# A change to a kernel

A Trainium2 kernel in raw Bass. Each change is traced through the code before it is run; then its result is given, and at the end why.

## The inputs

From the reference program:

~~~python
kernel_name = 'mk_audio_tower_d1_tok_audfeat1024_r4_b60842'
~~~

The reference program's inputs, by name, type and shape:

~~~text
x: float32 [32, 256, 256]
L0_tok_W: float32 [512, 256]
L0_tok_b: float32 [256]
L0_attn_emb_weight: float32 [32, 16]
L0_attn_qkv_w: float32 [3072, 256]
L0_attn_o_w: float32 [256, 1024]
L0_ffn_w_gate: int32 [768, 256]
L0_ffn_w_up: int32 [768, 256]
L0_ffn_w_down: int32 [256, 768]
~~~

## The kernel

This version passes the check below. Parts that the changes do not touch are left out, as marked.

~~~python
import math
from contextlib import ExitStack
from functools import partial
import numpy as np
import concourse.bass as bass
from concourse import mybir
F32 = mybir.dt.float32
F32R = mybir.dt.float32r
I32 = mybir.dt.int32
ALU = mybir.AluOpType
ACT = mybir.ActivationFunctionType
P = 128
B, T, D = 32, 256, 256
S = T - 1
H, DH = 16, 64
PAIRS = H // 2
INNER = H * DH
F = 768
KD = D // P
MT = F // P
TT = T // P
BUCKETS, MAX_DISTANCE = 32, 128
EPS = 1e-5
W_SCALE = 1.0 / 127.0
Q_SCALE = DH ** -0.5
HIGHEST = 3.0e38
REL = 2 * T - 1
WINDOW = T + P
# ... lines 29 to 31 left out
def bucket_one_hot():
    half = BUCKETS // 2
    exact = half // 2
    coeff = (half - exact) / math.log(MAX_DISTANCE / exact)
    rel = np.arange(REL) - (T - 1)
    dist = np.abs(rel)
# ... lines 38 to 44 stand in the diff
                 w_down, out):
    r_dram = nc.dram_tensor("readout_rows", [B, D], F32, kind="Internal").ap()
    rel_dram = nc.dram_tensor("bias_rows", [H, REL + 1], F32, kind="Internal").ap()
    ctx = ExitStack()
    with ctx:
        def sb(name, shape, dt=F32, where=ctx):
            return where.enter_context(nc.sbuf_tensor(name, shape, dt))
        def sem(name):
            return ctx.enter_context(nc.semaphore(name))
        wqk = sb("wqk", [P, 2, KD, 2 * INNER], F32R)
        wv = sb("wv", [P, 2, KD, INNER], F32R)
        wo = sb("wo", [P, 2, PAIRS, D], F32R)
        wg = sb("wg", [P, 2, KD, F], F32R)
        wu = sb("wu", [P, 2, KD, F], F32R)
        wd = sb("wd", [P, 2, MT, D], F32R)
        bias = sb("bias", [P, H, WINDOW])
        w1 = sb("w1", [P, KD, D])
# ... lines 62 to 232 stand in the diff
        v = sb("v", [P, TT, PAIRS, 4 * DH], F32R)
# ... lines 234 to 242 stand in the diff
        stats = sb("stats", [P, 2, TT, 6])
        mean_var = sb("mean_var", [P, 2, TT, 2])
# ... lines 245 to 257 stand in the diff
        tok_mm = sem("tok_mm")
        pre_done = sem("pre_done")
        gelu_done = sem("gelu_done")
# ... lines 261 to 269 left out
        v_mm, v_hi, v_lo = sem("v_mm"), sem("v_hi"), sem("v_lo")
# ... lines 271 to 279 left out
        h1_done = sem("h1_done")
# ... lines 281 to 294 left out
        def gu_at(G, table):
            i, g = divmod(G, PAIRS)
            return (i - 1, table[g]) if 1 <= i < B and g in table else None
        def tanh_tile(batch, m):
# ... lines 299 to 337 stand in the diff
                                       ).then_inc(ln_eps[n], 1)
                    pool.wait_ge(ln_eps[n], count(1, batch))
                    pool.tensor_tensor(rstd[:, n, :], var_eps[:, n, :], minus_half[:], ALU.pow
                                       ).then_inc(ln_rstd[n], 1)
                def normalise_probs(batch, g):
                    pool.wait_ge(inv_done, count(PAIRS, batch, g))
                    for hh in range(2):
                        pr = prob[:, g % 2, hh, :, 0:S]
                        by = inv[:, g % 2, hh].rearrange("p (t a) -> p t a", a=1).broadcast_to([P, TT, S])
                        pool.tensor_tensor(pr, pr, by, ALU.mult).then_inc(prob_done, 1)
                def heads_split(batch, g):
                    pool.wait_ge(o_added, count(PAIRS, batch, g))
                    pool.sem_inc(passed, 1)
                    pool.tensor_copy(oT[:, g % 2, 0, :], heads[:]).then_inc(o_hi, 1)
                    pool.wait_ge(o_hi, count(PAIRS, batch, g))
                    pool.tensor_tensor(oT[:, g % 2, 1, :], heads[:],
                                       oT[:, g % 2, 0, :].bitcast(F32), ALU.subtract).then_inc(o_lo, 1)
                def gated_lo(batch, m):
                    pool.wait_ge(h_hi, count(MT, batch, m))
                    pool.tensor_tensor(hT[:, m, 1, :], gated[:, m % 2, :], hT[:, m, 0, :].bitcast(F32),
                                       ALU.subtract).then_inc(h_lo, 1)
                layer_norm(0, 0)
                def step(G, i, g, prev, nxt):
                    if pair(G - 1):
                        normalise_probs(*pair(G - 1))
                    if i > 0 and g == 3:
                        layer_norm(1, i - 1)
                    if nxt and g == 2:
                        layer_norm(0, i + 1)
                    if gu_at(G - 1, GU_EARLY):
                        gated_lo(*gu_at(G - 1, GU_EARLY))
                    if gu_at(G - 1, GU_LATE):
                        gated_lo(*gu_at(G - 1, GU_LATE))
                    if pair(G - 2):
                        heads_split(*pair(G - 2))
                run(step)
                for m in range(MT):
                    gated_lo(B - 1, m)
            @block.tensor
            def _(pe):
                def split_mm(dst, lhs, rhs, ks, start=True, stop=True, skip=False, parts=PARTS):
                    mm = None
                    n, last = 0, len(ks) * len(parts) - 1
                    for k in ks:
                        for a, b in parts:
                            mm = pe.matmul(dst, lhs(a, k), rhs(b, k), start=(start and n == 0),
                                           stop=(stop and n == last), skip_group_check=skip)
# ... lines 385 to 391 stand in the diff
                                           w1[:, k, :], start=(k == 0), stop=(k == KD - 1))
                    mm.then_inc(tok_mm, 1)
                def norm_transposed(n, batch):
                    pe.wait_ge(ln_done[n], count(1, batch))
                    for k in range(KD):
                        for t in range(TT):
                            mm = pe.transpose(ps[:, bank_f, k * T + t * P:k * T + (t + 1) * P],
                                              normed[:, t, k * P:(k + 1) * P], ident[:])
                    mm.then_inc(lnT_mm[n], 1)
# ... lines 401 to 406 stand in the diff
                                      lambda a, k: wqk[:, a, k, c:c + P], lambda b, k: xnT[:, b, k, :],
                                      range(KD))
# ... lines 409 to 414 stand in the diff
                def scores(batch, g):
                    pe.wait_ge(qk_lo, count(PAIRS, batch, g))
                    if batch * PAIRS + g > 0:
                        pe.wait_ge(biased, count(H, batch, 2 * g - 1))
# ... lines 419 to 426 left out
                def probs_transposed(batch, g):
                    for hh in range(2):
                        pe.wait_ge(prob_done, count(H, batch, 2 * g + hh))
# ... lines 430 to 434 left out
                def values_probs(batch, g):
                    if g % 4 == 0:
                        pe.wait_ge(v_lo, count(4, batch, g // 4 * 2 + 1))
                    for hh in range(2):
                        pe.wait_ge(pT_lo, count(H, batch, 2 * g + hh))
                        for b in range(2):
                            for k in range(TT):
                                mm = pe.matmul(ps[:, bank_a, hh * T:(hh + 1) * T],
                                               v[:, k, g, hh * P:(hh + 1) * P], pT[:, hh, b, k, :],
                                               start=(b == 0 and k == 0), stop=(b == 1 and k == 1))
# ... lines 445 to 450 stand in the diff
                                      lambda b, k: wo[:, b, k, :], [g],
                                      start=(g == 0 and t == 0), stop=(g == PAIRS - 1), skip=True)
                    if g == PAIRS - 1:
# ... lines 454 to 463 left out
                def down(batch, has_lo):
                    for m in range(MT):
                        pe.wait_ge(h_lo, count(MT, batch, m))
                        for t in range(TT):
                            mm = split_mm(ps[:, bank_f, t * D:(t + 1) * D],
                                          lambda a, k: hT[:, k, a, t * P:(t + 1) * P],
                                          lambda b, k: wd[:, b, k, :], [m],
# ... lines 471 to 476 stand in the diff
                            if i >= 2:
                                pe.wait_ge(gated_done, count(MT, i - 2, MT - 1))
                            values(i, 0)
                        if g == 1 and i >= 2:
                            if nxt:
                                pe.wait_ge(pre_done, count(1, i + 1))
                            elif i < B:
                                pe.wait_ge(v_lo, count(4, i, 0))
                            else:
                                pe.wait_ge(gated_done, count(MT, i - 2, MT - 1))
                            down(i - 2, has_lo)
                        if g == 3:
                            if i < B:
                                pe.wait_ge(v_lo, count(4, i, 2))
                                values(i, 3)
                        if g == 4 and prev:
                            pe.wait_ge(v_lo, count(4, i, 3))
                            norm_transposed(1, i - 1)
                        if g == 5 and prev:
                            pe.wait_ge(gated_done, count(MT, i - 1, 0))
                            gate_up(i - 1, 1, has_lo)
                        if g == 6 and nxt:
                            if prev:
                                pe.wait_ge(gated_done, count(MT, i - 1, 2))
                            else:
                                pe.wait_ge(v_lo, count(4, i, 3))
                            norm_transposed(0, i + 1)
                        if g == 7 and prev:
                            pe.wait_ge(gated_done, count(MT, i - 1, 3))
                            gate_up(i - 1, 4, has_lo)
                    def late():
                        if g == 0 and nxt:
                            pe.wait_ge(v_lo, count(4, i, 0))
                            tokens(i + 1)
                        if g == 1 and i < B:
                            if i >= 2:
                                pe.wait_ge(out_done, count(1, i - 2))
                            else:
                                pe.wait_ge(pre_done, count(1, i + 1))
                            values(i, 1)
                        if g == 2 and i < B:
                            pe.wait_ge(v_lo, count(4, i, 1))
# ... lines 519 to 524 stand in the diff
                        if g == 6 and prev:
                            if nxt:
                                pe.wait_ge(lnT_lo[0], count(1, i + 1))
                            else:
                                pe.wait_ge(gated_done, count(MT, i - 1, 2))
                            gate_up(i - 1, 3, has_lo)
                        if g == 7 and prev:
                            pe.wait_ge(gated_done, count(MT, i - 1, 4))
                            gate_up(i - 1, 5, has_lo)
                    if pair(G + 1):
                        pe.wait_ge(qk_lo, count(PAIRS, *pair(G)))
# ... lines 536 to 539 left out
                    if pair(G - 2):
                        if pair(G - 3):
                            pe.wait_ge(o_added, count(PAIRS, *pair(G - 3)))
                        values_probs(*pair(G - 2))
                    if pair(G - 3):
                        bb, gg = pair(G - 3)
                        if gg == 0 and bb > 0:
                            pe.wait_ge(h1_done, count(1, bb - 1))
# ... lines 548 to 551 left out
                def finish(has_lo):
                    pe.wait_ge(out_done, count(1, B - 2))
                    norm_transposed(1, B - 1)
# ... lines 555 to 574 stand in the diff
                def norm_hi(n, batch):
                    act.wait_ge(lnT_mm[n], count(1, batch))
                    dst = (xnT, hnT)[n]
                    act.activation(dst[:, 0].rearrange("p k n -> p (k n)"), ps[:, bank_f, :], ACT.Copy
                                   ).then_inc(lnT_hi[n], 1)
                def queries_keys_hi(batch, g):
                    act.wait_ge(qk_mm, count(PAIRS, batch, g))
                    act.activation(qk[:, g % 2, 0], ps[:, bank_qk, :], ACT.Copy).then_inc(qk_hi, 1)
                def values_hi(batch, n):
                    t, half = V_GROUP[n]
                    act.wait_ge(v_mm, count(4, batch, n))
                    dst = v[:, t, half * 4:half * 4 + 4, :].rearrange("p g (s d) -> p g s d", d=DH)
                    src = ps[:, bank_f, :].rearrange("p (g s d) -> p g s d", s=2, d=DH)
                    act.activation(dst[:, :, 0:4:3, :], src, ACT.Copy).then_inc(v_hi, 1)
                def exps(batch, g, hh):
                    act.wait_ge(biased, count(H, batch, 2 * g + hh))
                    for t in range(TT):
                        pr = prob[:, g % 2, hh, t, 0:S]
                        ex = act.activation(pr, pr, ACT.Exp, bias=neg_top[:, g % 2, hh, t:t + 1],
                                            scale=-1.0, accum_out=total[:, g % 2, hh, t:t + 1])
# ... lines 595 to 608 left out
                def gated_hi(batch, m):
                    act.wait_ge(gated_done, count(MT, batch, m))
                    act.activation(hT[:, m, 0, :], gated[:, m % 2, :], ACT.Copy).then_inc(h_hi, 1)
                def step(G, i, g, prev, nxt):
# ... lines 613 to 622 left out
                    if gu_at(G - 1, GU_EARLY):
                        gated_hi(*gu_at(G - 1, GU_EARLY))
                    if pair(G + 1):
# ... lines 626 to 631 stand in the diff
                        norm_hi(1, i - 1)
                    if gu_at(G, GU_EARLY):
                        tanh(*gu_at(G, GU_EARLY))
                    if g == 6 and nxt:
                        norm_hi(0, i + 1)
                    if pair(G):
                        exps(i, g, 0)
                    if pair(G - 2):
# ... lines 640 to 647 stand in the diff
                tanh(B - 1, 0)
                for m in range(MT):
                    if m + 1 < MT:
                        tanh(B - 1, m + 1)
# ... lines 652 to 659 stand in the diff
                    ins.then_inc(pre_done, 1)
                def layer_sums(n, batch, src, ready):
                    dve.wait_ge(ready, count(1, batch))
# ... lines 663 to 677 left out
                def norm_lo(n, batch):
                    dst = (xnT, hnT)[n]
# ... lines 680 to 683 left out
                def queries_keys_lo(batch, g):
                    dve.wait_ge(qk_hi, count(PAIRS, batch, g))
                    dve.tensor_tensor(qk[:, g % 2, 1], ps[:, bank_qk, :], qk[:, g % 2, 0].bitcast(F32),
                                      ALU.subtract).then_inc(qk_lo, 1)
                def values_lo(batch, n):
                    t, half = V_GROUP[n]
                    dve.wait_ge(v_hi, count(4, batch, n))
                    dst = v[:, t, half * 4:half * 4 + 4, :].rearrange("p g (s d) -> p g s d", d=DH)
# ... lines 692 to 706 stand in the diff
                    dve.wait_ge(pT_hi, count(H, batch, 2 * g + hh))
                    hi, lo = (pT[:, hh, a].rearrange("p k q -> p (k q)") for a in range(2))
                    dve.tensor_tensor(lo, ps[:, bank_t[hh], :], hi.bitcast(F32), ALU.subtract
                                      ).then_inc(pT_lo, 1)
                def inverse(batch, g):
                    dve.wait_ge(exp_done, count(H, batch, 2 * g + 1))
                    dve.reciprocal(inv[:, g % 2], total[:, g % 2]).then_inc(inv_done, 1)
                def heads_added(batch, g):
                    dve.wait_ge(o_moved, count(PAIRS, batch, g))
                    if batch * PAIRS + g > 0:
                        dve.wait_ge(o_lo, batch * PAIRS + g)
                    dve.tensor_tensor(heads[0:DH, :], ps[0:DH, bank_a, 0:T], moved[DH:P, 0:T],
                                      ALU.add)
                    dve.tensor_tensor(heads[DH:P, :], ps[DH:P, bank_a, T:2 * T], moved[0:DH, T:2 * T],
# ... lines 721 to 727 stand in the diff
                def gating(batch, m):
                    dve.wait_ge(tanh_done, count(MT, batch, m))
                    th = tanh_tile(batch, m)
                    dve.scalar_tensor_tensor(th, th, 1.0, ps[:, gu_bank(batch, m), 0:T],
                                             ALU.add, ALU.mult).then_inc(gate_done, 1)
                    dve.wait_ge(gate_done, count(MT, batch, m))
                    if m >= 2:
                        dve.wait_ge(h_lo, count(MT, batch, m - 2))
                    dve.tensor_tensor(gated[:, m % 2, :], th, ps[:, gu_bank(batch, m), T:2 * T], ALU.mult
                                      ).then_inc(gated_done, 1)
                def output(batch):
                    dve.wait_ge(dn_mm, count(1, batch))
                    flat = h1[:].rearrange("p t n -> p (t n)")
                    dve.scalar_tensor_tensor(flat, ps[:, bank_f, :], 0.5 * W_SCALE ** 3, flat,
                                             ALU.mult, ALU.add).then_inc(out_done, 1)
                def step(G, i, g, prev, nxt):
# ... lines 744 to 761 left out
                    else:
                        if pair(G + 1):
# ... lines 764 to 769 stand in the diff
                        layer_var(0, i + 1)
                    if g == 2 and i > 0:
# ... lines 772 to 784 left out
                    if g == 2 and i > 0:
                        layer_sums(1, i - 1, h1, h1_done)
                    if g == 4 and nxt:
# ... lines 788 to 798 stand in the diff
                for m in range(MT):
                    gating(B - 1, m)
# ... lines 801 to 831 left out
~~~

## The check

Each version is built for the chip and then run in the instruction-level simulator with its race detector on. The run must end, and the outputs must be finite and agree with the reference within bounds. A version can fail by a data race, a semaphore race, a deadlock, NaN or inf, wrong values, a read of memory that it has not written, or a refusal by the build. The simulator fills memory that was never written with NaN and refuses most reads of bytes that still belong to an earlier tile.

## Change 1, to the kernel above

~~~diff
--- before.py
+++ after.py
@@ -38,7 +38,7 @@
     far = np.log(np.maximum(dist, 1).astype(np.float32) / np.float32(exact)) * np.float32(coeff)
     far = np.minimum(exact + far.astype(np.int32), half - 1)
     bucket = np.where(rel > 0, half, 0) + np.where(dist < exact, dist, far)
-    return (bucket[None, :] == np.arange(BUCKETS)[:, None]).astype(np.float32)
+    return (bucket[None, ::-1] == np.arange(BUCKETS)[:, None]).astype(np.float32)
 def count(per_batch, batch, k=0):
     return batch * per_batch + (k + 1)
 def tower_kernel(nc, x_cols, readout, tok_w, tok_b, emb, one_hot, w_qk, w_v, w_o, w_gate, w_up,
@@ -62,171 +62,10 @@
         ident = sb("ident", [P, P])
         ffn_has_lo = sb("ffn_has_lo", [1, 1], I32)
         ps = ctx.enter_context(nc.psum_tensor("ps", [P, 8, 512], F32))
-        setup = ExitStack()
-        with setup:
-            CH = 512
-            NST = 4
-            staged = sb("staged", [P, NST, CH], F32, setup)
-            staged_i = sb("staged_i", [P, NST, CH], I32, setup)
-            flipped = sb("flipped", [P, H, WINDOW], F32, setup)
-            exchange = sb("exchange", [P, P], F32, setup)
-            rt = sb("rt", [P, KD, B], F32, setup)
-            w2 = sb("w2", [P, KD, D], F32, setup)
-            b_row = sb("b_row", [1, D], F32, setup)
-            ones_row = sb("ones_row", [1, B], F32, setup)
-            emb_sb = sb("emb_sb", [BUCKETS, H], F32, setup)
-            hot_sb = sb("hot_sb", [BUCKETS, REL], F32, setup)
-            rel_sb = sb("rel_sb", [H, REL + 1], F32, setup)
-            r_sb = sb("r_sb", [B, D], F32, setup)
-            lo_square = sb("lo_square", [P, CH], F32, setup)
-            ones_col = sb("ones_col", [P, 1], F32, setup)
-            pieces = []
-            def piece(src, dst, is_int, scale_of=lambda column: 1.0):
-                k_all, n_all = dst.shape[2], dst.shape[3]
-                src3 = src.rearrange("(k p) n -> p k n", p=P)
-                ks = max(1, CH // n_all)
-                for k in range(0, k_all, ks):
-                    for n in range(0, n_all, CH):
-                        w = min(CH, n_all - n)
-                        pieces.append((src3[:, k:k + ks, n:n + w], dst[:, 0, k:k + ks, n:n + w],
-                                       dst[:, 1, k:k + ks, n:n + w], is_int, ks, w,
-                                       scale_of(n)))
-            piece(w_qk, wqk, False, lambda column: -Q_SCALE if column < INNER else 1.0)
-            piece(w_v, wv, False)
-            piece(w_o, wo, False)
-            piece(w_gate, wg, True)
-            piece(w_up, wu, True)
-            piece(w_down, wd, True)
-            integer_pieces = [n for n, p in enumerate(pieces) if p[3]]
-            lo_sums = sb("lo_sums", [P, len(integer_pieces)], F32, setup)
-            lo_sum = sb("lo_sum", [1, 1], F32, setup)
-            def stage(n):
-                _, _, _, is_int, ks, w, _ = pieces[n]
-                t = staged_i if is_int else staged
-                return t[:, n % NST, 0:ks * w].rearrange("p (k n) -> p k n", k=ks)
-            small_in = sem("small_in")
-            w1_in = sem("w1_in")
-            piece_in = [sem(f"piece_in{s}") for s in range(NST)]
-            piece_hi = sem("piece_hi")
-            piece_lo = sem("piece_lo")
-            masks = sem("masks")
-            rel_mm = sem("rel_mm")
-            rel_out = sem("rel_out")
-            rel_stored = sem("rel_stored")
-            r_mm = sem("r_mm")
-            r_out = sem("r_out")
-            r_stored = sem("r_stored")
-            flipped_in = sem("flipped_in")
-            bias_mm = sem("bias_mm")
-            bias_out = sem("bias_out")
-            lo_summed = sem("lo_summed")
-            lo_mm = sem("lo_mm")
-            lo_reduced = sem("lo_reduced")
-            with nc.Block() as block:
-                @block.sync
-                def _(sp):
-                    sp.dma_start(hot_sb[:], one_hot).then_inc(small_in, 16)
-                    sp.dma_start(emb_sb[:], emb).then_inc(small_in, 16)
-                    sp.dma_start(rt[:], readout.rearrange("(k p) n -> p k n", p=P)).then_inc(small_in, 16)
-                    sp.dma_start(b_row[:], tok_b.rearrange("(a n) -> a n", a=1)).then_inc(small_in, 16)
-                    sp.dma_start(w2[:], tok_w[D:2 * D, :].rearrange("(k p) n -> p k n", p=P)
-                                 ).then_inc(small_in, 16)
-                    sp.dma_start(w1[:], tok_w[0:D, :].rearrange("(k p) n -> p k n", p=P)).then_inc(w1_in, 16)
-                    for n, (src, _, _, _, _, _, _) in enumerate(pieces):
-                        if n >= NST:
-                            sp.wait_ge(piece_lo, n - NST + 1)
-                        sp.dma_start(stage(n), src).then_inc(piece_in[n % NST], 16)
-                    sp.wait_ge(w1_in, 16)
-                @block.gpsimd
-                def _(pool):
-                    pool.memset(ident[:], 0.0).then_inc(masks, 1)
-                    pool.memset(exchange[:], 0.0).then_inc(masks, 1)
-                    pool.memset(ones_row[:], 1.0).then_inc(masks, 1)
-                    pool.memset(ones_col[:], 1.0).then_inc(masks, 1)
-                    pool.wait_ge(masks, 4)
-                    pool.affine_select(out=ident[:], in_=ident[:], compare_op=ALU.not_equal, fill=1.0,
-                                       base=0, pattern=[[-1, P]], channel_multiplier=1).then_inc(masks, 1)
-                    pool.affine_select(out=exchange[:], in_=exchange[:], compare_op=ALU.not_equal,
-                                       fill=1.0, base=-(P - 1), pattern=[[1, P]],
-                                       channel_multiplier=1).then_inc(masks, 1)
-                    pool.wait_ge(rel_out, 2)
-                    pool.dma_start(rel_dram, rel_sb[:]).then_inc(rel_stored, 16)
-                    pool.wait_ge(r_out, 1)
-                    pool.dma_start(r_dram, r_sb[:]).then_inc(r_stored, 16)
-                    pool.wait_ge(rel_stored, 16)
-                    window = bass.AP(tensor=rel_dram.tensor, offset=0,
-                                     ap=[[1, P], [REL + 1, H], [1, WINDOW]])
-                    pool.dma_start(flipped[:], window).then_inc(flipped_in, 16)
-                    pool.wait_ge(r_stored, 16)
-                @block.tensor
-                def _(pe):
-                    pe.wait_ge(small_in, 5 * 16)
-                    pe.wait_ge(masks, 6)
-                    pe.matmul(ps[0:H, 0, 0:REL], emb_sb[:], hot_sb[:], start=True, stop=True
-                              ).then_inc(rel_mm, 1)
-                    for k in range(KD):
-                        pe.matmul(ps[0:B, 1, 0:D], rt[:, k, :], w2[:, k, :], start=(k == 0), stop=False)
-                    pe.matmul(ps[0:B, 1, 0:D], ones_row[:], b_row[:], start=False, stop=True
-                              ).then_inc(r_mm, 1)
-                    pe.wait_ge(flipped_in, 16)
-                    for h in range(H):
-                        if h >= 4:
-                            pe.wait_ge(bias_out, h - 4 + 1)
-                        pe.matmul(ps[:, 2 + h % 4, 0:WINDOW], exchange[:], flipped[:, h, :],
-                                  start=True, stop=True).then_inc(bias_mm, 1)
-                    pe.wait_ge(lo_summed, len(integer_pieces))
-                    pe.matmul(ps[0:1, 6, 0:len(integer_pieces)], ones_col[:], lo_sums[:], start=True,
-                              stop=True).then_inc(lo_mm, 1)
-                @block.scalar
-                def _(act):
-                    def sum_lo(n):
-                        _, _, lo, _, ks, w, _ = pieces[n]
-                        j = integer_pieces.index(n)
-                        act.wait_ge(piece_lo, n + 1)
-                        if j > 0:
-                            act.wait_ge(lo_summed, j)
-                        scratch = lo_square[:, 0:ks * w].rearrange("p (k n) -> p k n", k=ks)
-                        act.activation(scratch, lo.bitcast(F32), ACT.Square,
-                                       accum_out=lo_sums[:, j:j + 1]).then_inc(lo_summed, 1)
-                    for n, (_, hi, _, _, _, _, scale) in enumerate(pieces):
-                        act.wait_ge(piece_in[n % NST], 16 * (n // NST + 1))
-                        act.activation(hi, stage(n), ACT.Copy, scale=scale).then_inc(piece_hi, 1)
-                        if n >= len(pieces) - H:
-                            h = n - (len(pieces) - H)
-                            act.wait_ge(bias_mm, h + 1)
-                            act.activation(bias[:, h, :], ps[:, 2 + h % 4, 0:WINDOW], ACT.Copy,
-                                           scale=-1.0).then_inc(bias_out, 1)
-                        if n - 1 in integer_pieces:
-                            sum_lo(n - 1)
-                    sum_lo(len(pieces) - 1)
-                @block.vector
-                def _(dve):
-                    dve.memset(rel_sb[:], 0.0).then_inc(rel_out, 1)
-                    dve.wait_ge(rel_mm, 1)
-                    dve.wait_ge(rel_out, 1)
-                    dve.tensor_copy(rel_sb[:, 0:REL], ps[0:H, 0, 0:REL]).then_inc(rel_out, 1)
-                    dve.wait_ge(r_mm, 1)
-                    dve.tensor_copy(r_sb[:], ps[0:B, 1, 0:D]).then_inc(r_out, 1)
-                    for n, (_, hi, lo, _, _, _, scale) in enumerate(pieces):
-                        dve.wait_ge(piece_hi, n + 1)
-                        if scale == 1.0:
-                            dve.tensor_tensor(lo, stage(n), hi.bitcast(F32), ALU.subtract
-                                              ).then_inc(piece_lo, 1)
-                        else:
-                            dve.scalar_tensor_tensor(lo, stage(n), scale, hi.bitcast(F32), ALU.mult,
-                                                     ALU.subtract).then_inc(piece_lo, 1)
-                    dve.wait_ge(lo_mm, 1)
-                    dve.tensor_reduce(lo_sum[:], ps[0:1, 6, 0:len(integer_pieces)], mybir.AxisListType.X,
-                                      ALU.max).then_inc(lo_reduced, 1)
-                    dve.wait_ge(lo_reduced, 1)
-                    dve.tensor_scalar(ffn_has_lo[:], lo_sum[:], 0.0, None, ALU.is_gt
-                                      ).then_inc(lo_reduced, 1)
         xt = sb("xt", [P, 3, KD, T])
         r_rows = sb("r_rows", [P, D])
-        h1 = sb("h1", [P, TT, D])
         normed = sb("normed", [P, TT, D])
         xnT = sb("xnT", [P, 2, KD, T], F32R)
-        hnT = sb("hnT", [P, 2, KD, T], F32R)
         qk = sb("qk", [P, 2, 2, 2 * T], F32R)
         prob = sb("prob", [P, 2, 2, TT, T])
         pT = sb("pT", [P, 2, 2, TT, T], F32R)
@@ -234,9 +73,6 @@
         moved = sb("moved", [P, 2 * T])
         heads = sb("heads", [P, T])
         oT = sb("oT", [P, 2, 2, T], F32R)
-        hT = sb("hT", [P, MT, 2, T], F32R)
-        tanh_g = sb("tanh_g", [P, T])
-        gated = sb("gated", [P, 2, T])
         neg_top = sb("neg_top", [P, 2, 2, TT])
         total = sb("total", [P, 2, 2, TT])
         inv = sb("inv", [P, 2, 2, TT])
@@ -245,13 +81,83 @@
         var_eps = sb("var_eps", [P, 2, TT])
         rstd = sb("rstd", [P, 2, TT])
         minus_half = sb("minus_half", [P, TT])
+        NST, CH = 5, 512
+        with ExitStack() as early:
+            w2 = sb("w2", [P, KD, D], F32, early)
+            hot_sb = sb("hot_sb", [BUCKETS, REL], F32, early)
+            rel_sb = sb("rel_sb", [H, REL], F32, early)
+            r_sb = sb("r_sb", [B, D], F32, early)
+            b_row = sb("b_row", [1, D], F32, early)
+            rt = sb("rt", [P, KD, B], F32, early)
+            emb_sb = sb("emb_sb", [BUCKETS, H], F32, early)
+            ones_row = sb("ones_row", [1, B], F32, early)
+            ones_col = sb("ones_col", [P, 1], F32, early)
+            table = sb("table", [1, 2], F32, early)
+            lo_sums = sb("lo_sums", [P, 16], F32, early)
+            lo_sum = sb("lo_sum", [1, 1], F32, early)
+            lo_square = sb("lo_square", [P, CH], F32, early)
+            staged = sb("staged", [P, NST, CH], F32, early)
+        h1 = sb("h1", [P, TT, D])
+        hnT = sb("hnT", [P, 2, KD, T], F32R)
+        tanh_g = sb("tanh_g", [P, T])
+        gated = sb("gated", [P, 2, T])
+        hT = sb("hT", [P, MT, 2, T], F32R)
         bank_s = (0, 1)
         bank_t = (2, 3)
         bank_qk, bank_a, bank_o, bank_f = 4, 5, 6, 7
         V_GROUP = ((1, 0), (0, 0), (0, 1), (1, 1))
         V_EARLY, V_LATE = {0: 0, 3: 3}, {1: 1, 2: 2}
         GU_EARLY, GU_LATE = {5: 1, 7: 4}, {4: 0, 5: 2, 6: 3, 7: 5}
-        x_in = sem("x_in")
+        pieces = []
+        def piece(src, dst, is_int, scale, k, ks, n, w):
+            src3 = src.rearrange("(k p) n -> p k n", p=P)
+            pieces.append((src3[:, k:k + ks, n:n + w], dst[:, 0, k:k + ks, n:n + w],
+                           dst[:, 1, k:k + ks, n:n + w], is_int, ks, w, scale))
+        def rows(src, dst, is_int, scale, columns, w=CH):
+            for n in columns:
+                for k in range(KD):
+                    piece(src, dst, is_int, scale, k, 1, n, w)
+        rows(w_qk, wqk, False, -Q_SCALE, (0,))
+        rows(w_qk, wqk, False, 1.0, (INNER,))
+        rows(w_v, wv, False, 1.0, (0,))
+        rows(w_qk, wqk, False, -Q_SCALE, (CH,))
+        rows(w_qk, wqk, False, 1.0, (INNER + CH,))
+        rows(w_v, wv, False, 1.0, (CH,))
+        for k in range(0, PAIRS, 2):
+            piece(w_o, wo, False, 1.0, k, 2, 0, D)
+        for src, dst in ((w_gate, wg), (w_up, wu)):
+            rows(src, dst, True, 1.0, (0,))
+            rows(src, dst, True, 1.0, (CH,), F - CH)
+        for k in range(0, MT, 2):
+            piece(w_down, wd, True, 1.0, k, 2, 0, D)
+        QK_FIRST, V_FIRST, QK_ALL, V_ALL = 4, 6, 10, 12
+        integer_pieces = [n for n, p in enumerate(pieces) if p[3]]
+        PIECES_AT = {0: (6, 7, 8), 1: (9, 10, 11), 2: (12, 13, 14), 3: (15, 16), 4: (17, 18),
+                     5: (19, 20), 6: (21, 22), 7: (23, 24), 8: (25,), 9: (26,)}
+        def stage(n):
+            _, _, _, is_int, ks, w, _ = pieces[n]
+            s = staged[:, n % NST, 0:ks * w].rearrange("p (k n) -> p k n", k=ks)
+            return s.bitcast(I32) if is_int else s
+        w1_in = sem("w1_in")
+        hot_in = sem("hot_in")
+        r_in = sem("r_in")
+        piece_in = [sem(f"piece_in{s}") for s in range(NST)]
+        piece_hi = sem("piece_hi")
+        piece_lo = sem("piece_lo")
+        rel_mm = sem("rel_mm")
+        rel_out = sem("rel_out")
+        rel_stored = sem("rel_stored")
+        r_mm = sem("r_mm")
+        r_out = sem("r_out")
+        r_stored = sem("r_stored")
+        bias_in = [sem(f"bias_in{g}") for g in range(PAIRS)]
+        lo_summed = sem("lo_summed")
+        table_set = sem("table_set")
+        lo_mm = sem("lo_mm")
+        lo_reduced = sem("lo_reduced")
+        x_in = [sem(f"x_in{s}") for s in range(3)]
+        r_first = sem("r_first")
+        r_rows_in = sem("r_rows_in")
         out_free = sem("out_free")
         consts = sem("consts")
         passed = sem("passed")
@@ -299,39 +205,79 @@
             return moved[:, 0:T] if batch == B - 1 and m % 2 else tanh_g[:]
         def gu_bank(batch, m):
             return m if batch == B - 1 else bank_f
-        def run(step):
-            for G in range(B * PAIRS + 4):
+        BRANCH_AT = PAIRS + 4
+        def run(step, start=0, end=B * PAIRS + 4):
+            for G in range(start, end):
                 i, g = divmod(G, PAIRS)
                 step(G, i, g, 1 <= i < B, i < B - 1)
         with nc.Block() as block:
             @block.sync
             def _(sp):
-                def load(batch):
-                    sp.dma_start(xt[:, batch % 3], x_cols[batch]).then_inc(x_in, 16)
+                def load_x(batch):
+                    sp.dma_start(xt[:, batch % 3], x_cols[batch]).then_inc(x_in[batch % 3], 16)
+                def load_r(batch):
+                    sp.wait_ge(pre_done, count(1, batch - 1))
                     sp.dma_start(r_rows[:], r_dram[batch:batch + 1, :].broadcast_to([P, D])
-                                 ).then_inc(x_in, 16)
+                                 ).then_inc(r_rows_in, 16)
+                def load_piece(n):
+                    if n >= NST:
+                        sp.wait_ge(piece_lo, n - NST + 1)
+                    sp.dma_start(stage(n), pieces[n][0]).then_inc(piece_in[n % NST], 16)
+                def load_bias(g):
+                    window = bass.AP(tensor=rel_dram.tensor, offset=2 * g * (REL + 1),
+                                     ap=[[1, P], [REL + 1, 2], [1, WINDOW]])
+                    sp.dma_start(bias[:, 2 * g:2 * g + 2, :], window).then_inc(bias_in[g], 16)
                 def store(batch):
                     sp.wait_ge(out_done, count(1, batch))
                     sp.dma_start(out[batch, 0:P, :], h1[:, 0, :]).then_inc(out_free, 16)
                     sp.dma_start(out[batch, P:S, :], h1[0:S - P, 1, :]).then_inc(out_free, 16)
-                sp.dma_start(h1[:, 0, :], tok_w[0:P, :]).then_inc(out_free, 16)
-                sp.dma_start(h1[:, 1, :], tok_w[0:P, :]).then_inc(out_free, 16)
-                load(0)
-                for i in range(B + 1):
+                sp.dma_start(rt[:], readout.rearrange("(k p) n -> p k n", p=P)).then_inc(r_in, 16)
+                sp.dma_start(w2[:], tok_w[D:2 * D, :].rearrange("(k p) n -> p k n", p=P)).then_inc(r_in, 16)
+                load_x(0)
+                sp.dma_start(w1[:], tok_w[0:D, :].rearrange("(k p) n -> p k n", p=P)).then_inc(w1_in, 16)
+                for n in range(NST):
+                    load_piece(n)
+                sp.wait_ge(rel_stored, 16)
+                load_bias(0)
+                load_x(1)
+                for n in range(NST, len(pieces)):
+                    load_piece(n)
+                    if n == 6:
+                        load_bias(1)
+                    if n == 9:
+                        load_r(1)
+                        load_bias(2)
+                    if n in (11, 13, 15, 17, 19):
+                        load_bias((n - 5) // 2)
+                    if n == 20:
+                        load_x(2)
+                        load_r(2)
+                for i in range(2, B + 1):
                     if i + 1 < B:
-                        sp.wait_ge(pre_done, count(1, i))
-                        if i >= 2:
-                            sp.wait_ge(h1_done, count(1, i - 2))
-                        load(i + 1)
-                    if i >= 2:
-                        store(i - 2)
+                        sp.wait_ge(h1_done, count(1, i - 2))
+                        load_x(i + 1)
+                        load_r(i + 1)
+                    store(i - 2)
                 store(B - 1)
-                sp.wait_ge(out_free, 32 * (B + 1))
+                sp.wait_ge(out_free, 32 * B)
             @block.gpsimd
             def _(pool):
+                pool.memset(ones_row[:], 1.0).then_inc(consts, 1)
+                pool.memset(ones_col[:], 1.0).then_inc(consts, 1)
+                pool.memset(table[:], 1.0).then_inc(consts, 1)
+                pool.memset(ident[:], 0.0).then_inc(consts, 1)
+                pool.wait_ge(consts, 4)
+                pool.affine_select(out=ident[:], in_=ident[:], compare_op=ALU.not_equal, fill=1.0,
+                                   base=0, pattern=[[-1, P]], channel_multiplier=1).then_inc(consts, 1)
                 pool.memset(minus_half[:], -0.5).then_inc(consts, 1)
                 pool.memset(prob[:], 0.0).then_inc(consts, 1)
-                pool.wait_ge(consts, 2)
+                pool.wait_ge(rel_out, 1)
+                pool.dma_start(rel_dram[:, 0:REL], rel_sb[:]).then_inc(rel_stored, 16)
+                pool.wait_ge(r_out, 1)
+                pool.dma_start(r_dram, r_sb[:]).then_inc(r_stored, 16)
+                pool.wait_ge(r_stored, 16)
+                pool.dma_start(r_rows[:], r_dram[0:1, :].broadcast_to([P, D])).then_inc(r_first, 16)
+                pool.wait_ge(consts, 7)
                 def layer_norm(n, batch):
                     pool.wait_ge(ln_var[n], count(1, batch))
                     pool.tensor_scalar(var_eps[:, n, :], mean_var[:, n, :, 1], EPS, None, ALU.add
@@ -385,7 +331,7 @@
                             n += 1
                     return mm
                 def tokens(batch):
-                    pe.wait_ge(x_in, count(32, batch, 31))
+                    pe.wait_ge(x_in[batch % 3], 16 * (batch // 3 + 1))
                     for t in range(TT):
                         for k in range(KD):
                             mm = pe.matmul(ps[:, bank_f, t * D:(t + 1) * D], xt[:, batch % 3, k, t * P:(t + 1) * P],
@@ -401,6 +347,8 @@
                 def queries_keys(batch, g):
                     if g == 0:
                         pe.wait_ge(lnT_lo[0], count(1, batch))
+                    if batch == 0 and g % 4 == 0:
+                        pe.wait_ge(piece_lo, QK_ALL if g else QK_FIRST)
                     for j in range(2):
                         c = j * INNER + g * P
                         mm = split_mm(ps[:, bank_qk, j * T:(j + 1) * T],
@@ -409,6 +357,8 @@
                     mm.then_inc(qk_mm, 1)
                 def values(batch, n):
                     t, half = V_GROUP[n]
+                    if batch == 0 and n % 2 == 0:
+                        pe.wait_ge(piece_lo, V_ALL if n else V_FIRST)
                     split_mm(ps[:, bank_f, :], lambda a, k: xnT[:, a, k, t * P:(t + 1) * P],
                              lambda b, k: wv[:, b, k, half * 512:(half + 1) * 512], range(KD)
                              ).then_inc(v_mm, 1)
@@ -445,6 +395,8 @@
                     mm.then_inc(av_mm, 1)
                 def project(batch, g):
                     pe.wait_ge(o_lo, count(PAIRS, batch, g))
+                    if batch == 0 and g % 2 == 0:
+                        pe.wait_ge(piece_lo, V_ALL + g // 2 + 1)
                     for t in range(TT):
                         mm = split_mm(ps[:, bank_o, t * D:(t + 1) * D],
                                       lambda a, k: oT[:, g % 2, a, t * P:(t + 1) * P],
@@ -471,6 +423,11 @@
                                           start=(m == 0 and t == 0), stop=(m == MT - 1), skip=True,
                                           parts=PARTS if has_lo else RHS_HI_ONLY)
                     mm.then_inc(dn_mm, 1)
+                def low_halves():
+                    pe.wait_ge(v_lo, count(4, 1, 3))
+                    pe.wait_ge(lo_summed, len(integer_pieces))
+                    pe.matmul(ps[0:1, bank_f, 0:len(integer_pieces)], ones_col[:],
+                              lo_sums[:, 0:len(integer_pieces)], start=True, stop=True).then_inc(lo_mm, 1)
                 def step(has_lo, G, i, g, prev, nxt):
                     def early():
                         if g == 0 and i < B:
@@ -519,6 +476,8 @@
                             values(i, 2)
                         if g == 4 and prev:
                             gate_up(i - 1, 0, has_lo)
+                        if G == BRANCH_AT - 1:
+                            low_halves()
                         if g == 5 and prev:
                             pe.wait_ge(gated_done, count(MT, i - 1, 1))
                             gate_up(i - 1, 2, has_lo)
@@ -555,20 +514,41 @@
                     for m in range(MT):
                         gate_up(B - 1, m, has_lo)
                     down(B - 1, has_lo)
-                pe.wait_ge(consts, 2)
+                pe.wait_ge(hot_in, 32)
+                pe.matmul(ps[0:H, 0, 0:REL], emb_sb[:], hot_sb[:], start=True, stop=True).then_inc(rel_mm, 1)
+                pe.wait_ge(r_in, 48)
+                pe.wait_ge(consts, 5)
+                for k in range(KD):
+                    pe.matmul(ps[0:B, 1, 0:D], rt[:, k, :], w2[:, k, :], start=(k == 0), stop=False)
+                pe.matmul(ps[0:B, 1, 0:D], ones_row[:], b_row[:], start=False, stop=True).then_inc(r_mm, 1)
+                pe.wait_ge(w1_in, 16)
                 tokens(0)
-                pe.wait_ge(pre_done, count(1, 0))
                 norm_transposed(0, 0)
                 queries_keys(0, 0)
+                run(partial(step, None), 0, BRANCH_AT)
+                pe.wait_ge(lo_reduced, 2)
                 has_lo = pe.value_load(ffn_has_lo[:], min_val=0, max_val=1)
                 with pe.If(has_lo == 1):
-                    run(partial(step, True))
+                    run(partial(step, True), BRANCH_AT)
                     finish(True)
                 with pe.Else():
-                    run(partial(step, False))
+                    run(partial(step, False), BRANCH_AT)
                     finish(False)
             @block.scalar
             def _(act):
+                def piece_high(n):
+                    _, hi, _, _, _, _, scale = pieces[n]
+                    act.wait_ge(piece_in[n % NST], 16 * (n // NST + 1))
+                    act.activation(hi, stage(n), ACT.Copy, scale=scale).then_inc(piece_hi, 1)
+                def sum_lo(n):
+                    _, _, lo, _, ks, w, _ = pieces[n]
+                    j = integer_pieces.index(n)
+                    act.wait_ge(piece_lo, n + 1)
+                    if j > 0:
+                        act.wait_ge(lo_summed, j)
+                    scratch = lo_square[:, 0:ks * w].rearrange("p (k n) -> p k n", k=ks)
+                    act.activation(scratch, lo.bitcast(F32), ACT.Square,
+                                   accum_out=lo_sums[:, j:j + 1]).then_inc(lo_summed, 1)
                 def gelu(batch):
                     act.wait_ge(pre_done, count(1, batch))
                     act.activation(token_tile(batch), token_tile(batch), ACT.Gelu).then_inc(gelu_done, 1)
@@ -626,6 +606,11 @@
                         queries_keys_hi(*pair(G + 1))
                     if gu_at(G - 1, GU_LATE):
                         gated_hi(*gu_at(G - 1, GU_LATE))
+                    for n in PIECES_AT.get(G - 1, ()):
+                        if n in integer_pieces:
+                            sum_lo(n)
+                    for n in PIECES_AT.get(G, ()):
+                        piece_high(n)
                     if v_at(G, V_EARLY):
                         values_hi(*v_at(G, V_EARLY))
                     if g == 4 and prev:
@@ -640,8 +625,19 @@
                         heads_moved(*pair(G - 2))
                     if pair(G - 1):
                         probs_hi(*pair(G - 1), 0)
+                act.dma_start(hot_sb[:], one_hot).then_inc(hot_in, 16)
+                act.dma_start(emb_sb[:], emb).then_inc(hot_in, 16)
+                act.dma_start(b_row[:], tok_b.rearrange("(a n) -> a n", a=1)).then_inc(r_in, 16)
+                act.wait_ge(consts, 3)
+                act.activation(table[:, 0:1], table[:, 1:2], ACT.Gelu).then_inc(table_set, 1)
+                for n in range(QK_FIRST):
+                    piece_high(n)
                 gelu(0)
+                act.wait_ge(table_set, 1)
+                act.activation(table[:, 0:1], table[:, 1:2], ACT.Exp).then_inc(table_set, 1)
+                piece_high(4)
                 norm_hi(0, 0)
+                piece_high(5)
                 queries_keys_hi(0, 0)
                 run(step)
                 norm_hi(1, B - 1)
@@ -652,8 +648,20 @@
                     gated_hi(B - 1, m)
             @block.vector
             def _(dve):
+                def piece_low(n):
+                    _, hi, lo, _, _, _, scale = pieces[n]
+                    dve.wait_ge(piece_hi, n + 1)
+                    if scale == 1.0:
+                        dve.tensor_tensor(lo, stage(n), hi.bitcast(F32), ALU.subtract).then_inc(piece_lo, 1)
+                    else:
+                        dve.scalar_tensor_tensor(lo, stage(n), scale, hi.bitcast(F32), ALU.mult,
+                                                 ALU.subtract).then_inc(piece_lo, 1)
                 def pre_gelu(batch):
                     dve.wait_ge(tok_mm, count(1, batch))
+                    if batch == 0:
+                        dve.wait_ge(r_first, 16)
+                    else:
+                        dve.wait_ge(r_rows_in, 16 * batch)
                     for t in range(TT):
                         ins = dve.tensor_tensor(token_tile(batch)[:, t, :], ps[:, bank_f, t * D:(t + 1) * D],
                                                 r_rows[:], ALU.add)
@@ -692,15 +700,20 @@
                     src = ps[:, bank_f, :].rearrange("p (g s d) -> p g s d", s=2, d=DH)
                     dve.tensor_tensor(dst[:, :, 1:3, :], src, dst[:, :, 0:4:3, :].bitcast(F32),
                                       ALU.subtract).then_inc(v_lo, 1)
+                def falling(h, first):
+                    at = bias[:, h, first:first + 1]
+                    return bass.AP(tensor=at.tensor, offset=at.offset, ap=[at.ap[0], [-1, S]])
                 def add_bias(batch, g):
                     dve.wait_ge(s_mm, count(PAIRS, batch, g))
+                    if batch == 0:
+                        dve.wait_ge(bias_in[g], 16)
                     dve.sem_inc(passed, 1)
                     for hh in range(2):
                         for t in range(TT):
                             b0 = (TT - 1 - t) * P
                             ins = dve.tensor_tensor_reduce(
                                 prob[:, g % 2, hh, t, 0:S], ps[:, bank_s[hh], t * T:t * T + S],
-                                bias[:, 2 * g + hh, b0:b0 + S], 1.0, HIGHEST, ALU.add, ALU.min,
+                                falling(2 * g + hh, WINDOW - 1 - b0), 1.0, HIGHEST, ALU.add, ALU.min,
                                 neg_top[:, g % 2, hh, t:t + 1])
                         ins.then_inc(biased, 1)
                 def probs_lo(batch, g, hh):
@@ -721,7 +734,8 @@
                                       ALU.add).then_inc(o_added, 1)
                 def residual(batch):
                     dve.wait_ge(op_mm, count(1, batch))
-                    dve.wait_ge(out_free, count(32, batch, 31))
+                    if batch > 0:
+                        dve.wait_ge(out_free, 32 * batch)
                     dve.tensor_tensor(h1[:].rearrange("p t n -> p (t n)"), ps[:, bank_o, :],
                                       token_tile(batch).rearrange("p t n -> p (t n)"), ALU.add
                                       ).then_inc(h1_done, 1)
@@ -764,6 +778,8 @@
                             queries_keys_lo(*pair(G + 1))
                         if pair(G):
                             add_bias(i, g)
+                    for n in PIECES_AT.get(G, ()):
+                        piece_low(n)
                     if g == 1 and i >= 2:
                         output(i - 2)
                     if g == 1 and nxt:
@@ -788,11 +804,27 @@
                         if prev:
                             dve.wait_ge(lnT_mm[1], count(1, i - 1))
                         normalise(0, i + 1, token_tile(i + 1))
+                    if G == BRANCH_AT - 1:
+                        any_low_half()
+                def any_low_half():
+                    dve.wait_ge(lo_mm, 1)
+                    dve.tensor_reduce(lo_sum[:], ps[0:1, bank_f, 0:len(integer_pieces)], mybir.AxisListType.X,
+                                      ALU.max).then_inc(lo_reduced, 1)
+                    dve.wait_ge(lo_reduced, 1)
+                    dve.tensor_scalar(ffn_has_lo[:], lo_sum[:], 0.0, None, ALU.is_gt).then_inc(lo_reduced, 1)
+                dve.wait_ge(rel_mm, 1)
+                dve.tensor_scalar(rel_sb[:], ps[0:H, 0, 0:REL], -1.0, None, ALU.mult).then_inc(rel_out, 1)
+                dve.wait_ge(r_mm, 1)
+                dve.tensor_copy(r_sb[:], ps[0:B, 1, 0:D]).then_inc(r_out, 1)
+                for n in range(QK_FIRST):
+                    piece_low(n)
                 pre_gelu(0)
                 layer_sums(0, 0, token_tile(0), gelu_done)
                 layer_var(0, 0)
+                piece_low(4)
                 normalise(0, 0, token_tile(0))
                 norm_lo(0, 0)
+                piece_low(5)
                 queries_keys_lo(0, 0)
                 run(step)
                 norm_lo(1, B - 1)
~~~

### Trace

1. Hunks in order.
   - `bucket_one_hot` reverses its columns.
   - The separate setup block and its tensors go; `h1`, `hnT`, `hT`, `tanh_g`, `gated` move.
   - `early` tensors are allocated and freed, and the moved tensors follow them. There is a new `pieces` order, `PIECES_AT`, and semaphores `x_in[3]`, `bias_in[8]`, `r_first`, `r_rows_in`, `table_set`.
   - SP gets a new load order. Pool gets memsets, `rel_dram`/`r_dram` stores and `consts` up to 7.
   - PE gets `piece_lo` waits, `low_halves` (bank 7) and a branch at G=12.
   - ACT gets `piece_high`, `sum_lo` and table warm-ups.
   - DVE gets `piece_low`, `falling`, `any_low_half` and new `out_free` waits.

2. Is the bias still right? Formerly `bias[p,w]` was -rel[127-p+w], read at w=b0+j, giving index 127-p+b0+j. Now `rel_sb` is -1.0 times the reversed row, so `bias[p,w]` is -rel[510-p-w]. `falling(..., WINDOW - 1 - b0)` reads w=383-b0-j, so the index is 127-p+b0+j. Equal. For t=1, w runs 383 to 129; for t=0, 255 to 1: in bounds. The DRAM window reaches column 127+383=510, and `rel_dram[:, 0:REL]` writes 0..510, so unwritten column 511 is not read. The step of -1 lies in the free dimension with dim 0 kept from `at.ap[0]`, which meets the partition rule of the Trainium skill's SBUF page.

3. Piece list: qk 0-3, v 4-5, qk 6-9, v 10-11, wo 12-15, gate 16-19, up 20-23, down 24-26. That is 27 pieces, of which 11 are integer, within `lo_sums` 16. `PIECES_AT` covers 6..26 once each; 0..5 come before the loop. `queries_keys(0,0)` needs columns 0-127 of each half and waits 4; g=4 starts at column 512 and waits 10. `values` n=0,1 use half 0 (wait 6), n=2,3 half 1 (wait 12). `project(0,6)` waits 12+3+1=16, covering wo rows 6 and 7. All match.

4. Does the five-slot ring wedge? `load_piece(n)` waits `piece_lo` ≥ n-4, that is, piece n-5 fully consumed. No step holds more than three pieces, so n-5 always belongs to an earlier step. At G=1 piece 11 needs count 7, piece 6, done at G=0. At G=9 piece 26 needs count 22, piece 21, done at G=6. Before the loop, ACT runs 0-3, `gelu(0)`, 4, `norm_hi`, 5; DVE runs 0-3, `pre_gelu`, `layer_sums`, `layer_var`, 4, `normalise`, `norm_lo`, 5. Each wait points to something already issued. Each slot has one DMA in flight per semaphore, as the DMA page asks.

5. SP's other waits. `rel_stored` needs only `hot_in`, PE, DVE and Pool's first DMA; `x_in[0]` and `w1` are issued before it. `load_r(1)`, after piece 9 (count 5), waits `pre_done` 1, which needs `r_first` and `tok_mm`, neither dependent on later SP work. Bias loads fall at n=6,9,11,13,15,17,19, giving g=1..7. Bias 7 follows piece 19, needing count 15, piece 14 from G=2; it is used at G=7. `load_r(2)` at n=20 waits `pre_done` 2, batch 1's `pre_gelu`, whose inputs SP has already issued. No cycle.

6. Steady state. At i=2: `load_x(3)` waits `h1_done` for batch 0, the owner of slot 0; `load_r(3)` waits `pre_done` 3; then `store(0)`. A middle trip, i=15, loads 16 into slot 1 after batch 13, also slot 1. At i=31 nothing is loaded; i=32 stores 30, then 31. `residual(b)` waits 32b, all stores up to b-1, and the end waits 32*32. With `x_in[s]` there is one outstanding load per semaphore. Consistent.

7. Can a first read of `r_rows` or `r_dram` be unordered? Pool waits `r_stored`, then loads into `r_rows`; DVE waits `r_first` and increments `pre_done`; SP's `load_r(1)` follows that. The DRAM write is therefore ordered through Pool and DVE to SP.

8. The overlay. In allocation order, sizes per partition: w2 2048, hot 2044, rel 2044, r 1024, b_row 1024, small items, lo_square 2048, staged 10240: about 21000 bytes. The later group is 2048+4096+1024+2048+12288=21504. If it starts at the same place, `h1` covers `w2`; `hnT` hot/rel and perhaps the head of `r_sb`; `tanh_g` and `gated` cover r_sb, b_row, the small items and `lo_sums`; `hT` covers most of `lo_square` and `staged`.

9. Is `h1` written too early? `residual(0)` needs `op_mm` after `project(0,7)` at G=10; `w2` was read by the first PE matmuls, completed by `r_mm`, on which DVE waited. Safe. `rel_sb` is read by Pool's DMA, then `rel_stored` → SP → `bias_in[0]` → DVE → the rest. `r_sb` is covered by step 7.

10. Are `lo_sums`, `lo_square` and `staged` finished before `gated`, `tanh_g`, `hT`? `low_halves` waits `lo_summed` 11, whose last `sum_lo(26)` (ACT, G=10) waited `piece_lo` 27. PE waits `lo_reduced` 2 before the branch, and the first gate matmul (G=12) and `norm_transposed(1,0)` follow it. ACT's `hnT` and tanh writes, and DVE's `gated`, follow those. `lo_sum` is read by the second `lo_reduced` instruction. This also orders the wg, wu, wd pieces before use.

11. Bank 7 at G=11: `low_halves` waits `v_lo` of (1,3), so values' ACT and DVE reads are over; the next bank-7 writer comes after `lo_reduced` 2. Could this wait deadlock, since parts of `step` are left out? At g=0 the passing `late` waits `v_lo(i,0)` for an early group of the same step, including G=8 with heads in flight; the G=11 wait is the same shape, with no pieces at G=11. `has_lo` is None only for G<12, and printed `gate_up`/`down` uses begin at G=12 or later.

12. `consts`: PE needs ident, the fifth; ACT needs table, the third; both come from one Pool queue. Pool waits 4 before `affine_select`, and 7 before `layer_norm`, so the `prob` memset precedes `ln_rstd`, `normalise` and `add_bias`. `r_in` takes SP and ACT DMAs, but its only wait, 48, is the full total. `table_set` orders the two ACT writes.

13. Operands: Pool touches no PSUM; `rel_sb` is made by DVE from PSUM; `staged.bitcast(I32)` keeps four bytes. Banks 0 and 1 are read by DVE before `qk_lo`, on which `scores(0,0)` waits. Unsettled: whether the builder accepts handles used after `early` closes; the Trainium skill does not say.

14. Forecast: no fault on the printed lines. The riskiest access is the write of `gated`/`hT` over `lo_sums` and `staged`, closed by `pe.wait_ge(lo_reduced, 2)` together with `pe.wait_ge(lo_summed, len(integer_pieces))`. A pass is expected; the remaining doubt is the left-out step order and the early-freed handles.

Verdict before the run: it passes the check (chance of passing: 82 in 100).

### Result

The version passed the check. It also gave the right result on a Trainium2 chip.

## Why change 1 passed

A near version was refused by the build:

~~~text
ValueError: I-62: neuron-cc cannot compile the DMA traced at kernel.py:228. Its source access pattern on bias_rows is [[-1, 128], [512, 2], [1, 384]] ([step, count] in elements, after Bass reshaped it to match the other side), starting at element 127. Dim 0 has a step of -1, and only a later dim may step backwards through DRAM. Issue one DMA for each step of dim 0, or copy in forward order and reorder afterwards (a matmul with a flipped identity reverses the partitions of finite values).
  line 855, in kernel: done = run_bass_kernel_spmd(nc, [arrays], core_ids=[0])
~~~

From that version to this one (the hunks that bear on the fault; 5 others are left out):

~~~diff
--- before.py
+++ after.py
@@ -39,5 +39,5 @@
     far = np.minimum(exact + far.astype(np.int32), half - 1)
     bucket = np.where(rel > 0, half, 0) + np.where(dist < exact, dist, far)
-    return (bucket[None, :] == np.arange(BUCKETS)[:, None]).astype(np.float32)
+    return (bucket[None, ::-1] == np.arange(BUCKETS)[:, None]).astype(np.float32)
 def count(per_batch, batch, k=0):
     return batch * per_batch + (k + 1)
@@ -224,7 +225,7 @@
                     sp.dma_start(stage(n), pieces[n][0]).then_inc(piece_in[n % NST], 16)
                 def load_bias(g):
-                    window = bass.AP(tensor=rel_dram.tensor, offset=2 * g * (REL + 1) + P - 1,
-                                     ap=[[-1, P], [REL + 1, 2], [1, WINDOW]])
-                    sp.dma_start(bias[:, 2 * g:2 * g + 2, :], window).then_inc(bias_in, 16)
+                    window = bass.AP(tensor=rel_dram.tensor, offset=2 * g * (REL + 1),
+                                     ap=[[1, P], [REL + 1, 2], [1, WINDOW]])
+                    sp.dma_start(bias[:, 2 * g:2 * g + 2, :], window).then_inc(bias_in[g], 16)
                 def store(batch):
                     sp.wait_ge(out_done, count(1, batch))
@@ -697,8 +701,11 @@
                     dve.tensor_tensor(dst[:, :, 1:3, :], src, dst[:, :, 0:4:3, :].bitcast(F32),
                                       ALU.subtract).then_inc(v_lo, 1)
+                def falling(h, first):
+                    at = bias[:, h, first:first + 1]
+                    return bass.AP(tensor=at.tensor, offset=at.offset, ap=[at.ap[0], [-1, S]])
                 def add_bias(batch, g):
                     dve.wait_ge(s_mm, count(PAIRS, batch, g))
                     if batch == 0:
-                        dve.wait_ge(bias_in, count(16, g, 15))
+                        dve.wait_ge(bias_in[g], 16)
                     dve.sem_inc(passed, 1)
                     for hh in range(2):
@@ -707,5 +714,5 @@
                             ins = dve.tensor_tensor_reduce(
                                 prob[:, g % 2, hh, t, 0:S], ps[:, bank_s[hh], t * T:t * T + S],
-                                bias[:, 2 * g + hh, b0:b0 + S], 1.0, HIGHEST, ALU.add, ALU.min,
+                                falling(2 * g + hh, WINDOW - 1 - b0), 1.0, HIGHEST, ALU.add, ALU.min,
                                 neg_top[:, g % 2, hh, t:t + 1])
                         ins.then_inc(biased, 1)
~~~

The place where the change could most easily break is the mirrored bias load. The old setup reversed partitions with the `exchange` matmul, which the change removes, so the mirror must come from elsewhere.

The near version put it in the DMA: `offset=2 * g * (REL + 1) + P - 1` with `ap=[[-1, P], ...]`. The build refused that pattern on `bias_rows`: dim 0 has step -1, and "only a later dim may step backwards through DRAM". The message is the source of this rule.

This version reads forward, `ap=[[1, P], [REL + 1, 2], [1, WINDOW]]`. The mirror is split between `bucket[None, ::-1]` and `falling`, which steps -1 along the free dimension of an SBUF operand and keeps `at.ap[0]` as the partition step. That agrees with the SBUF page: a compute engine takes partitions from dim 0 alone, at exactly one row.

The values agree. `bias[p, w]` holds -rel[510-p-w]; at w = 383-b0-j the index is 127-p+b0+j, the old one. Reads stay within w = 1 to 383, and the DRAM window ends at column 510, the last that `rel_dram[:, 0:REL]` writes.

The trace in hindsight. The forecast was right. Step 2 decided it: it recomputed the reversed index, both ranges of w, the last DRAM column and the partition step of `falling`. It did not ask whether the DMA's own pattern runs forward, the point on which the near version failed. Recounted: 27 pieces, 11 of them integer; 21000 bytes against 21504; `lo_summed` reaching 11 after piece 26. Step 11 rested partly on left-out parts of `step`. Step 13 left open the handles used after `early` closes; the build and the runs settle that for this kernel.

To carry over. When a flip moves out of a matmul into access patterns, check the sign of dim 0 in each DRAM-side DMA pattern. Then recompute the mirrored index and its end columns against the old one.
